# A change to a kernel

A Trainium2 kernel in raw Bass. Each change is traced through the code before it is run; then its result is given, and at the end why.

## The inputs

From the reference program:

~~~python
kernel_name = 'mk_cond_resid_d4_seqx_r4_4a1b00'
~~~

The reference program's inputs, by name, type and shape:

~~~text
x: float32 [64, 64, 1024]
itok_B_0_7: int32 [64]
itok_B_0_15: int32 [64]
itok_B_4_50: int32 [64]
itok_B_0_23: int32 [64]
L0_cond_W: float32 [1024, 1024]
L0_cond_Wr: float32 [8, 1024]
L0_cond_A: float32 [8, 16, 1024]
L0_cond_B: float32 [8, 1024, 16]
L1_cond_weights: float32 [16, 64, 64]
L2_cond_A: float32 [64, 1024, 16]
L2_cond_B: float32 [64, 16, 1024]
L3_cond_W: float32 [1024, 1024]
L3_cond_b: float32 [1024]
L3_cond_lora_As: float32 [32, 1024, 16]
L3_cond_lora_Bs: float32 [32, 16, 1024]
~~~

## The kernel

This version passes the check below. Parts that the changes do not touch are left out, as marked.

~~~python
import numpy as np
import concourse.bass as bass
from concourse import mybir
from contextlib import ExitStack
P = 128
TOKENS = 128
HALF = 512
STRASSEN = 416
S_ORDER = (0, 2, 1, 3)
def at(i, n):
    return i == n
def build(nc, x, stat, mov, a0, wr, wc, u3, u2k, d3k, bias3, lang_ids, ids, out):
    F32, F32R, I32, U32 = mybir.dt.float32, mybir.dt.float32r, mybir.dt.int32, mybir.dt.uint32
    ACT = mybir.ActivationFunctionType
    ALU = mybir.AluOpType
    TILES, _, KB, _ = x.shape
    D = KB * P
    EXPERTS = wr.shape[2]
    TB = wc.shape[1]
    BT = TOKENS // TB
    RANK = u2k.shape[3]
    BR = BT * RANK
    ER = EXPERTS * RANK
    HL = ER + EXPERTS
    MD = 2 * BR
# ... lines 26 to 28 left out
    hi, lo = 0, 1
    PASSES = ((hi, hi), (lo, hi), (hi, lo))
    M0_BLOCKS, B0_BLOCK, U2_BLOCKS = list(range(KB)), KB, list(range(KB + 1, 2 * KB + 1))
    D_CHUNKS, M3_CHUNKS = (0, 1, 2), (3, 4)
    TOGETHER, HALF_KB = 2, KB // 2
    M0_FIRST = M0_BLOCKS[HALF_KB:] + M0_BLOCKS[:HALF_KB]
    M0_BY_TWO = [s + h for s in range(HALF_KB) for h in (0, HALF_KB)]
    GROUPS = [(c, s) for c in D_CHUNKS for s in M0_FIRST + [B0_BLOCK]]
    GROUPS += [(3, s) for s in U2_BLOCKS + [B0_BLOCK] + M0_BLOCKS]
    GROUPS += [(4, s) for s in M0_BY_TWO + U2_BLOCKS + [B0_BLOCK]]
    G = len(GROUPS)
    FIRST = [min(g for g in range(G) if GROUPS[g][0] == c) for c in range(5)]
    LAST = [max(g for g in range(G) if GROUPS[g][0] == c) for c in range(5)]
    PER = HALF // RANK
    ROW = (KB + 1) * RANK
    RAW_AT, FULL = 2 * ROW, 2 * ROW + KB * RANK
    RING, BANKS = 4, 4
    STORES = 8
    SH = STRASSEN
    PL = D - 2 * SH
    PH = PL // 2
    SEGMENTS = {3: ((slice(0, PH), 0), (slice(PH, HALF), PL)), 4: ((slice(0, PH), PH), (slice(PH, HALF), PL + SH))}
    def stat_adds(g):
        return sum(GROUPS[n][1] in M0_BLOCKS for n in range(g + 1))
    def stats(g):
        return g - TOGETHER + 1
    def slot_loads(g):
        return g // RING + (1 if g % RING >= TOGETHER else 0)
    def halves(g, h):
        return h * TOGETHER + g + 1
    def piece(c, k):
        return c * KB + k
    def diagonal(c, k):
        parts = []
        for cols, first in SEGMENTS.get(c, ()):
            low, high = max(first, k * P), min(first + cols.stop - cols.start, (k + 1) * P)
            if low < high:
                parts.append((slice(cols.start + low - first, cols.start + high - first), slice(low - k * P, high - k * P)))
        return parts
    def mov_adds(c, k):
        return sum(len(diagonal(n // KB, n % KB)) for n in range(piece(c, k) + 1))
    def pieces_at(g):
        return [(c + 1, g - FIRST[c]) for c in range(4) if FIRST[c] <= g < FIRST[c] + KB]
    U3_FIRST, U3_UNITS = 1, 2 * NE3 * RANK // P
    OWN_FIRST, OWN = FIRST[3] + KB + 1, PER // 4
    def u3_at(g):
        return [g - U3_FIRST] if U3_FIRST <= g < U3_FIRST + U3_UNITS else []
    def tu_unit(g):
        c, s = GROUPS[g]
        return U3_UNITS + (c - M3_CHUNKS[0]) * KB + s - U2_BLOCKS[0]
    UNITS = U3_UNITS + 2 * KB
    def rows_stored(q):
        return sum(32 if n < U3_UNITS else 64 for n in range(q % 2, q + 1, 2))
    HL_AT = FIRST[3] + KB + 3
    M_DONE = FIRST[4] + len(M0_BLOCKS) - 1
    def combined(g):
        if FIRST[4] + 3 <= g <= FIRST[4] + KB + 1 and (g - FIRST[4]) % 2:
            return [(g - FIRST[4] - 3) // 2]
        return []
    MD_AT, P_AT, WCOLS = HL, HL + MD, HL + MD + PL
    YCOLS = MD + D
    YE = (0, MD + PL, MD + PL + SH, YCOLS)
    Y = [slice(a, b) for a, b in zip(YE, YE[1:])]
    OW = [b - a for a, b in zip(YE, YE[1:])]
    OK = [slice(MD if n == 0 else 0, OW[n]) for n in range(3)]
    OX = [slice(max(0, YE[n] - MD), YE[n + 1] - MD) for n in range(3)]
    YP, YL, YR = Y
    X0_AT, X1_AT, OWN_AT, S12_AT = [(G - 4 + n) % RING for n in range(4)]
    PAIRS = TILES // 2
    t2 = nc.dram_tensor("t2", (NE2, P, FULL), F32R, kind="Internal").ap()
    t3 = nc.dram_tensor("t3", (NE3, P, FULL), F32R, kind="Internal").ap()
    tu2 = nc.dram_tensor("tu2", (NE2, RANK, 2, D), F32R, kind="Internal").ap()
    tu3 = nc.dram_tensor("tu3", (NE3, RANK, 2, D), F32R, kind="Internal").ap()
    ctx = ExitStack()
    with ctx:
        def sb(name, shape, dt=F32):
            return ctx.enter_context(nc.sbuf_tensor(name, shape, dt))
        def pair(name, shape):
            return [sb(f"{name}_hi", shape, F32R), sb(f"{name}_lo", shape, F32R)]
        def raw_lo(name, shape):
            with nc.sbuf_tensor(f"{name}_raw", shape, F32) as raw:
                pass
            return raw, sb(f"{name}_lo", shape, F32R)
        def split_pair(name, shape):
            raw, lower = raw_lo(name, shape)
            return raw, [sb(f"{name}_hi", shape, F32R), lower]
        EVEN = 32
        sb("even_w", [P, EVEN])
        with ExitStack() as stages:
            md_a = stages.enter_context(nc.sbuf_tensor("md_a", [P, PER, 2 * ROW], F32R))
            md_b = stages.enter_context(nc.sbuf_tensor("md_b", [P, PER, 2 * ROW], F32R))
        mdst = [md_a, md_b, md_a]
        ROOM = (SH + 2 * EVEN - 1) // (2 * EVEN) * 2 * EVEN
        HALF_W = [P, HALF_KB, ROOM]
        kept_bytes = 2 * (KB * WCOLS + 3 * HALF_KB * ROOM) * 4
        gap_bytes = 8 * HALF_KB * ROOM * 4 - 2 * KB * HALF * 4
        assert (kept_bytes + gap_bytes) % (8 * EVEN) == 0
        assert 0 <= gap_bytes and 2 * PER * 2 * ROW * 4 <= kept_bytes + gap_bytes
        with ExitStack() as chunks:
            def chunk(name):
                with nc.sbuf_tensor(f"{name}_raw", [P, KB, HALF], F32) as raw:
                    pass
                lower = chunks.enter_context(nc.sbuf_tensor(f"{name}_lo", [P, KB, HALF], F32R))
                upper = chunks.enter_context(nc.sbuf_tensor(f"{name}_hi", [P, KB, HALF], F32R))
                return raw, [upper, lower]
            chunks.enter_context(nc.sbuf_tensor("before", [P, (kept_bytes + gap_bytes) // 4], F32))
            raw_b, chunk_b = chunk("chunk_b")
            raw_a, chunk_a = chunk("chunk_a")
        mraw, mchunk = [raw_a, raw_b], [chunk_a, chunk_b]
        w_raw, w = split_pair("w", [P, KB, WCOLS])
        def own(v):
            return v[:, :, 0:SH]
        def half_split(name):
            raw, both = split_pair(name, HALF_W)
            return own(raw), [own(v) for v in both]
        B11, B21, B22 = [[own(v) for v in pair(name, HALF_W)] for name in ("B11", "B21", "B22")]
        T1raw, T1 = half_split("T1")
        T2raw, T2 = half_split("T2")
        T3raw, T3 = half_split("T3")
        T4raw, T4 = half_split("T4")
        with ExitStack() as late:
            def late_sb(name, shape, dt=F32):
                return late.enter_context(nc.sbuf_tensor(name, shape, dt))
            yraw, y = [], []
            for n in range(2):
                with nc.sbuf_tensor(f"y{n}_raw", [P, YCOLS], F32) as raw:
                    pass
                yraw.append(raw)
                lower = late_sb(f"y{n}_lo", [P, YCOLS], F32R)
                y.append([late_sb(f"y{n}_hi", [P, YCOLS], F32R), lower])
            up2_wide = late_sb("up2", [P, BR + D], F32R)
            up3 = late_sb("up3", [P, D], F32R)
            outb = late_sb("outb", [P, D])
            part1 = late_sb("part1", [P, SH])
            part2 = late_sb("part2", [P, SH])
            late_bytes = (4 * YCOLS + BR + 3 * D + 2 * SH) * 4
        up2 = up2_wide[:, BR:BR + D]
        hole_a = sb("hole_a", [P, max(2 * KB * HALF, (late_bytes + 8 * EVEN - 1) // (8 * EVEN) * 2 * EVEN)])
        sraw, st = [], []
        for n in range(RING):
            if at(n, OWN_AT):
                with ExitStack() as own:
                    u2s = own.enter_context(nc.sbuf_tensor("u2s", [P, KB, 2, BT, RANK], F32R))
                    d3m = own.enter_context(nc.sbuf_tensor("d3m", [P, KB, 2, BT, RANK], F32R))
                    bias_row = own.enter_context(nc.sbuf_tensor("bias_row", [P, D], F32))
            raw, both = split_pair(f"stat{n}", [P, KB, P])
            sraw.append(raw)
            st.append(both)
        rraw, rst = [], []
        for n in range(2):
            raw, both = split_pair(f"rows{n}", [P, HALF])
            rraw.append(raw)
            rst.append(both)
        x0raw, x0, x1raw, x1 = sraw[X0_AT], st[X0_AT], sraw[X1_AT], st[X1_AT]
        upper, lower = slice(0, HALF_KB), slice(HALF_KB, KB)
        def blocks(rows):
            return rows[:, :].rearrange("p (k t) -> p k t", k=HALF_KB)
        Sraw = [sraw[S12_AT][:, upper, :], sraw[S12_AT][:, lower, :], blocks(rraw[0]), blocks(rraw[1])]
        S = [[st[S12_AT][n][:, upper, :] for n in (hi, lo)], [st[S12_AT][n][:, lower, :] for n in (hi, lo)],
             [blocks(rst[0][n]) for n in (hi, lo)], [blocks(rst[1][n]) for n in (hi, lo)]]
        A11, A12 = [v[:, upper, :] for v in x0], [v[:, lower, :] for v in x0]
        A22 = [v[:, lower, :] for v in x1]
        b03 = pair("b03", [P, YCOLS])
        mdraw = sb("mdraw", [P, 2 * BT, FULL], F32R)
        ident = sb("ident", [P, P])
        mixraw = sb("mixraw", [P, P])
        mixid, mix = zip(*[split_pair(f"mix{n}", [P, P]) for n in range(2)])
        IDS_ROWS = 32
        ids_sb = sb("ids_sb", [3 * IDS_ROWS, TILES * BT], I32)
        iota_e = sb("iota_e", [P, EXPERTS])
        rbias = sb("rbias", [P, TILES, EXPERTS])
        va = sb("va", [2 * BR, BR])
        vhi = sb("vhi", [BR, BR])
        vlo = sb("vlo", [BR, BR])
        vsum = [sb(f"vsum{n}", [BR, BR]) for n in range(2)]
        vrows = sb("vrows", [BR, BR, 2, 2], F32R)
        vturned = sb("vturned", [P, BR])
        udb = [sb(f"udb{n}", [P, BR], F32R) for n in range(3)]
        h2stack = sb("h2stack", [P, BT, RANK, 2, 2], F32R)
        h3stack = sb("h3stack", [P, BT, RANK, 2, 2], F32R)
        h2T = sb("h2T", [P, TOKENS], F32R)
        h3T = sb("h3T", [P, TOKENS], F32R)
        with ExitStack() as setup:
            lang_sb = setup.enter_context(nc.sbuf_tensor("lang_sb", [P, TILES * BT], I32))
            lang_f = setup.enter_context(nc.sbuf_tensor("lang_f", [P, TILES], F32))
        hg = sb("hg", [P, EXPERTS, RANK])
        hgT = [pair("hgTa", [P, TOKENS]), pair("hgTb", [P, TOKENS])]
        lg = sb("lg", [P, EXPERTS])
        top = sb("top", [P, 8])
        topi = sb("topi", [P, 8], U32)
        topf = sb("topf", [P, 2])
        gdiff = sb("gdiff", [P, 1])
        gexp = sb("gexp", [P, 1])
        gden = sb("gden", [P, 1])
        grec = sb("grec", [P, 1])
        gw = sb("gw", [P, 2])
        gsel = sb("gsel", [P, 2, EXPERTS])
        gates = sb("gates", [P, EXPERTS])
        def bank(name):
            return ctx.enter_context(nc.psum_tensor(name, [P, HALF], F32))
        ps_d = [bank(f"ps_d{n}") for n in range(3)]
        ps_w = bank("ps_w")
        ps_o = [bank(f"ps_o{n}") for n in range(3)]
        ps_s = bank("ps_s")
        ps_hgT, ps_h2T, ps_h3T = ps_s[:, 0:TOKENS], ps_s[:, TOKENS:2 * TOKENS], ps_s[:, 2 * TOKENS:3 * TOKENS]
        ps_ud = ps_s[0:2 * BR, 3 * TOKENS:3 * TOKENS + 2 * BR]
        ps_g = [*ps_o, ps_s]
        ps_x = ps_d[1]
        TURN_B, TURN_A = TILES - 2, TILES - 1
        up2_b, up3_b = [v[:, :, :].rearrange("p k t -> p (k t)")[:, 0:D] for v in (x0[hi], mdraw)]
        outb_b = x0raw[:, :, :].rearrange("p k t -> p (k t)")
        def plain_bank(t):
            return ps_d[0] if (t // 2 + t) % 2 == 0 else ps_d[2]
        def out_bank(turn, n):
            if at(turn, TURN_B):
                return (plain_bank(TILES - 1), plain_bank(TILES - 2), ps_x)[n]
            return ps_o[n]
        def sem(name):
            return ctx.enter_context(nc.semaphore(name))
# ... lines 248 to 271 left out
        dve_va, dve_vparts, dve_vsum, dve_vrows, dve_vturned, dve_udb = map(
            sem, ("dve_va", "dve_vparts", "dve_vsum", "dve_vrows", "dve_vturned", "dve_udb"))
# ... lines 274 to 285 left out
        CONSTS = 6
        SETS = BT + 2
        SQUARE = 32
        def pairs(step):
            step(0, False, False)
            step(1, True, False)
            for j in range(2, PAIRS - 1):
                step(j, True, True)
        def numbers(j):
            return 2 * j, 2 * j + 1, 2 * j - 2, 2 * j - 1, 2 * j - 3
        block = ctx.enter_context(nc.Block())
        @block.sync
        def _(sp):
            ids_at = ids_sb[:, :].rearrange("o (t b) -> o t b", b=BT)
            def load_stat(g):
                slot = g % RING
                if g >= RING:
                    sp.wait_ge(pe_group, g - RING + 1)
                sp.dma_start(sraw[slot][:, :, :], stat[GROUPS[g][1]]).then_inc(ld_stat[slot], 16)
            def load_piece(c, k):
                if c >= 2 and k == 0:
                    sp.wait_ge(pe_group, LAST[c - 2] + 1)
                sp.dma_start(mraw[c % 2][:, k, :], mov[c][:, k, :]).then_inc(ld_mov[c % 2][k], 16)
            def load_u3(u):
                if u >= 2:
                    sp.wait_ge(st_rows[u % 2], rows_stored(u - 2))
                rows, cols = u // 2 * P, u % 2 * HALF
                sp.dma_start(rraw[u % 2][:, :], u3[rows:rows + P, cols:cols + HALF]).then_inc(ld_u3[u % 2], 16)
            def store_rows(table, q, e, columns):
                n = P // RANK
                for part in (hi, lo):
                    for cols, first in columns:
                        rows = table[e * n:(e + 1) * n, :, part, first:first + cols.stop - cols.start].rearrange("a r c -> (a r) c")
                        sp.dma_start(rows.bitcast(F32), rst[q % 2][part][:, cols].bitcast(F32)).then_inc(st_rows[q % 2], 16)
            def store_u2(g):
                c, s = GROUPS[g]
                sp.wait_ge(dve_ev, g + 1)
                store_rows(tu2, tu_unit(g), s - U2_BLOCKS[0], SEGMENTS[c])
            def store_md(c, n):
                if n == 0:
                    sp.wait_ge(dve_ev, LAST[c] + 1)
                table, first = (t2, c * PER) if c < 2 else (t3, 0)
                own = slice(n * PER // STORES, (n + 1) * PER // STORES)
                sp.dma_start(table[first + own.start:first + own.stop, :, 0:RAW_AT].rearrange("a p f -> p a f").bitcast(F32),
                             mdst[c][:, own, :].bitcast(F32)).then_inc(st_md[c], 16)
            def store_own(n):
                first = n * OWN
                table, source, first = (t2, u2k, first) if first < NE2 else (t3, d3k, first - NE2)
                sp.dma_start(table[first:first + OWN, :, RAW_AT:FULL].bitcast(F32),
                             source[first:first + OWN].rearrange("a p k r -> a p (k r)")).then_inc(st_own, 16)
            def load_half(g, h):
                own = slice(h * HALF_KB, (h + 1) * HALF_KB)
                sp.dma_start(sraw[g][:, own, :], stat[GROUPS[g][1]][:, own, :]).then_inc(ld_half[g][h], 16)
            load_half(0, 0)
            load_piece(0, 0)
# ... lines 341 to 347 left out
            for g in range(TOGETHER, RING - 1):
                load_stat(g)
            sp.dma_start(lang_sb[:, :], lang_ids[None, :].to_broadcast([P, TILES * BT])).then_inc(ld_lang, 16)
            for which in range(3):
                own = ids[which * TILES * BT:(which + 1) * TILES * BT]
                sp.dma_start(ids_sb[which * IDS_ROWS:which * IDS_ROWS + 1, :], own[None, :]).then_inc(ld_ids, 16)
            load_piece(1, 0)
            def index(which, t, n):
                return [sp.value_load(ids_at[which * IDS_ROWS:which * IDS_ROWS + 1, t, b:b + 1], min_val=0, max_val=n - 1) for b in range(BT)]
            chosen2, chosen3 = {}, {}
            def choose(t):
                chosen2[t], chosen3[t] = index(AD2, t, NE2), index(AD3, t, NE3)
            def load_md(t):
                if not at(t, 0):
                    sp.wait_ge(pool_mb, t)
                    sp.wait_ge(pool_ud, 2 * t)
                for b in range(BT):
                    sp.dma_start(mdraw[:, b, :].bitcast(F32), t2[chosen2[t][b]].bitcast(F32)).then_inc(ld_md, 16)
                for b in range(BT):
                    sp.dma_start(mdraw[:, BT + b, :].bitcast(F32), t3[chosen3[t][b]].bitcast(F32)).then_inc(ld_md, 16)
            def load_mix(t, turn):
                chosen = index(COND, t, wc.shape[0])
                if not at(turn, 0):
                    sp.wait_ge(pool_mix, turn)
                for b in range(BT):
                    own = slice(b * TB, (b + 1) * TB)
                    sp.dma_start(mixraw[own, own], wc[chosen[b]]).then_inc(ld_mix, 16)
            def up_rows(chosen, table, up, arrived):
                for b in range(BT):
                    twice = table[chosen[b]].rearrange("r h c -> (r h) c")[:, None, :].to_broadcast([2 * RANK, 2, D])
                    sp.dma_start(up[b * 2 * BR:(b + 1) * 2 * BR, :].bitcast(F32), twice.bitcast(F32)).then_inc(arrived, 16)
            def load_up2(t):
                if not at(t, 0):
                    sp.wait_ge(pe_up2, t)
                up_rows(chosen2.pop(t), tu2, up2, ld_up2)
            def load_up3(t):
                if not at(t, 0):
                    sp.wait_ge(pe_out[2], t)
                up_rows(chosen3.pop(t), tu3, up3, ld_up3)
            def store_out(t):
                for n in range(3):
                    sp.wait_ge(dve_out[n], t + 1)
                sp.dma_start(out[t], outb[:, :]).then_inc(st_out, 16)
            def load_x0(j):
                if at(j, 0):
                    sp.wait_ge(pe_group, G - 3)
                else:
                    sp.wait_ge(pe_p[1], j)
                sp.dma_start(x0raw[:, :, :], x[2 * j]).then_inc(ld_x0, 16)
            def load_x1(j):
                if at(j, 0):
                    sp.wait_ge(pe_group, G - 2)
                else:
                    sp.wait_ge(pe_p[3], j)
                sp.dma_start(x1raw[:, :, :], x[2 * j + 1]).then_inc(ld_x1, 16)
            def load_s2(j):
                if at(j, 0):
                    sp.wait_ge(pe_group, G)
                else:
                    sp.wait_ge(pe_p[5], j)
                sp.dma_start(Sraw[1], x[2 * j][:, upper, :]).then_inc(ld_s[1], 16)
            def load_s3(j):
                if at(j, 0):
                    sp.wait_ge(st_rows[0], rows_stored(UNITS - 2))
                else:
                    sp.wait_ge(pe_p[6], j)
                sp.dma_start(Sraw[2], x[2 * j][:, upper, :]).then_inc(ld_s[2], 16)
            def load_s4(j):
                if at(j, 0):
                    sp.wait_ge(st_rows[1], rows_stored(UNITS - 1))
                else:
                    sp.wait_ge(pe_p[2], j)
                sp.dma_start(Sraw[3], x[2 * j][:, lower, :]).then_inc(ld_s[3], 16)
            for g in range(G):
# ... lines 422 to 448 left out
                if g == HL_AT - 2:
                    for made in D_CHUNKS:
                        sp.wait_ge(st_md[made], 16 * STORES)
                    sp.dma_start(w_raw[:, :, 0:ER], a0).then_inc(ld_hl, 16)
                    sp.dma_start(w_raw[:, :, ER:HL], wr).then_inc(ld_hl, 16)
            choose(1)
            load_s3(0)
# ... lines 456 to 461 left out
            sp.wait_ge(pe_group, G - 1)
            sp.dma_start(bias_row[:, :], bias3[None, :].to_broadcast([P, D])).then_inc(ld_bias, 16)
            def step(j, back, fin):
                a, b, a1, b1, b2 = numbers(j)
# ... lines 466 to 520 left out
        def _(pool):
# ... lines 522 to 531 left out
            def stat_identity(g):
                s = GROUPS[g][1]
                if s in M0_BLOCKS:
                    raw = sraw[g % RING]
                    if g < TOGETHER:
                        pool.wait_ge(ld_half[g][s // HALF_KB], 16)
                    else:
                        pool.wait_ge(ld_stat[g % RING], 16 * slot_loads(g))
                    nc.gpsimd.tensor_tensor(out=raw[:, s, :], in0=raw[:, s, :], in1=ident[:, :], op=ALU.add).then_inc(pool_stat, 1)
            def mov_identity(c, k):
                for cols, ones in diagonal(c, k):
                    own = mraw[c % 2][:, k, cols]
                    pool.wait_ge(ld_mov[c % 2][k], 16 * (c // 2 + 1))
                    nc.gpsimd.tensor_tensor(out=own, in0=own, in1=ident[:, ones], op=ALU.add).then_inc(pool_mov, 1)
            for g in range(3):
                stat_identity(g)
# ... lines 548 to 552 left out
            def place_w(t):
                pool.wait_ge(ld_md, 16 * 2 * BT * (t + 1))
                if at(t, 0):
                    for made in D_CHUNKS:
                        pool.wait_ge(st_md[made], 16 * STORES)
                else:
                    pool.wait_ge(pe_hl, t)
                for part in (hi, lo):
                    rows = mdraw[:, :, part * ROW:part * ROW + KB * RANK]
                    last = nc.gpsimd.tensor_copy(w[part][:, :, MD_AT:P_AT].rearrange("p k (q r) -> p k q r", r=RANK),
                                                 rows.rearrange("p q (k r) -> p k q r", r=RANK))
                last.then_inc(pool_md, 1)
            def place_b(t):
                if not at(t, 0):
                    pool.wait_ge(pe_xp, t)
                for part in (hi, lo):
                    rows = mdraw[:, :, part * ROW + KB * RANK:(part + 1) * ROW]
                    last = nc.gpsimd.tensor_copy(b03[part][:, 0:MD].rearrange("p (q r) -> p q r", r=RANK), rows)
                last.then_inc(pool_mb, 1)
            def ud_lo(t):
                for n, (first, dst) in enumerate(((0, u2s), (BT, d3m))):
                    raw = mdraw[:, first:first + BT, RAW_AT:FULL].bitcast(F32).rearrange("p b (k r) -> p b k r", r=RANK)
                    pool.wait_ge(act_ud, 2 * t + n + 1)
                    nc.gpsimd.tensor_tensor(out=dst[:, :, lo, :, :].rearrange("p k b r -> p b k r"), in0=raw,
                                            in1=dst[:, :, hi, :, :].rearrange("p k b r -> p b k r").bitcast(F32),
                                            op=ALU.subtract).then_inc(pool_ud, 1)
            def mix_identity(t):
                pool.wait_ge(ld_mix, 16 * BT * (t + 1))
                if t > 1:
                    pool.wait_ge(pe_mix, t - 1)
                nc.gpsimd.tensor_tensor(out=mixid[t % 2][:, :], in0=mixraw[:, :], in1=ident[:, :], op=ALU.add).then_inc(pool_mix, 1)
            def place_udb(t):
                if not at(t, 0):
                    pool.wait_ge(pe_up2, t)
                pool.wait_ge(dve_udb, t + 1)
                nc.gpsimd.tensor_copy(up2_wide[:, 0:BR], udb[t % 3][:, :]).then_inc(pool_udb, 1)
            def sums(j):
                def combine(dst, in0, in1, op):
                    nc.gpsimd.tensor_tensor(out=dst, in0=in0, in1=in1, op=op).then_inc(pool_s, 1)
# ... lines 592 to 623 left out
            def last(j):
                a, b, a1, b1, b2 = numbers(j)
                place_udb(a1)
                sums(j)
                place_w(b)
                ud_lo(b)
                mix_identity(b1)
                place_udb(b1)
                mix_identity(TURN_B)
                place_b(b)
                mix_identity(TURN_A)
# ... lines 635 to 637 left out
        def _(act):
            def round_to(dst, src):
                return nc.scalar.activation(dst, src, ACT.Copy)
            def stat_hi(g):
                if GROUPS[g][1] in M0_BLOCKS:
                    act.wait_ge(pool_stat, stat_adds(g))
                else:
                    act.wait_ge(ld_stat[g % RING], 16 * slot_loads(g))
                round_to(st[g % RING][hi][:, :, :], sraw[g % RING][:, :, :]).then_inc(act_stat, 1)
            def piece_hi(c, k):
                if diagonal(c, k):
                    act.wait_ge(pool_mov, mov_adds(c, k))
                else:
                    act.wait_ge(ld_mov[c % 2][k], 16 * (c // 2 + 1))
                round_to(mchunk[c % 2][hi][:, k, :], mraw[c % 2][:, k, :]).then_inc(act_mov, 1)
            def u3_hi(u):
                act.wait_ge(ld_u3[u % 2], 16 * (u // 2 + 1))
                round_to(rst[u % 2][hi][:, :], rraw[u % 2][:, :]).then_inc(act_u3, 1)
            def group_hi(g):
# ... lines 657 to 672 left out
                else:
# ... lines 674 to 680 left out
                    else:
                        block = T3raw[:, s, :] if s < HALF_KB else B22[hi][:, s - HALF_KB, :]
                    round_to(block, src[:, cols]).then_inc(act_ev, 1)
            def t_hi(n):
                act.wait_ge(dve_t4, n + 1)
                for raw, both in ((T1raw, T1), (T2raw, T2), (T3raw, T3), (T4raw, T4)):
                    last = round_to(both[hi][:, n, :], raw[:, n, :])
                last.then_inc(act_t, 1)
            def half_hi(g, h):
                own = slice(h * HALF_KB, (h + 1) * HALF_KB)
                if h == GROUPS[g][1] // HALF_KB:
                    act.wait_ge(pool_stat, stat_adds(g))
                else:
                    act.wait_ge(ld_half[g][h], 16)
                round_to(st[g][hi][:, own, :], sraw[g][:, own, :]).then_inc(act_half, 1)
            half_hi(0, 0)
            piece_hi(0, 0)
# ... lines 698 to 704 left out
            def x0_hi(j):
                act.wait_ge(ld_x0, 16 * (j + 1))
                round_to(x0[hi][:, :, :], x0raw[:, :, :]).then_inc(act_x0, 1)
            for g in range(G):
# ... lines 709 to 718 left out
                if g == HL_AT:
                    act.wait_ge(ld_hl, 32)
                    round_to(w[hi][:, :, 0:HL], w_raw[:, :, 0:HL]).then_inc(act_hl, 1)
            def x1_hi(j):
                act.wait_ge(ld_x1, 16 * (j + 1))
                round_to(x1[hi][:, :, :], x1raw[:, :, :]).then_inc(act_x1, 1)
            def s_hi(j):
                for n, which in enumerate(S_ORDER):
                    act.wait_ge(pool_s, 4 * j + n + 1)
                    round_to(S[which][hi], Sraw[which]).then_inc(act_s, 1)
            def ud_hi(t):
                act.wait_ge(ld_md, 16 * 2 * BT * (t + 1))
                if not at(t, 0):
                    act.wait_ge(pe_ud, t)
                for first, dst in ((0, u2s), (BT, d3m)):
                    raw = mdraw[:, first:first + BT, RAW_AT:FULL].bitcast(F32).rearrange("p b (k r) -> p b k r", r=RANK)
                    round_to(dst[:, :, hi, :, :].rearrange("p k b r -> p b k r"), raw).then_inc(act_ud, 1)
            def mix_hi(t):
                act.wait_ge(pool_mix, t + 1)
                round_to(mix[t % 2][hi][:, :], mixid[t % 2][:, :]).then_inc(act_mix, 1)
            def gate_exp(t):
                act.wait_ge(dve_diff, t + 1)
                nc.scalar.activation(gexp[:, :], gdiff[:, :], ACT.Exp).then_inc(act_exp, 1)
            def hidden(t, rows, cols):
                return out_bank(t, 0)[rows, cols][:, :, None].to_broadcast([TB, RANK, 2])
            def h2_hi(t):
                act.wait_ge(pe_h, t + 1)
                for b in range(BT):
                    rows = slice(b * TB, (b + 1) * TB)
                    last = round_to(h2stack[rows, b, :, :, 0], hidden(t, rows, slice(b * RANK, (b + 1) * RANK)))
                last.then_inc(act_h2, 1)
            def h3_hi(t):
                act.wait_ge(pe_h3, t + 1)
                for b in range(BT):
                    rows = slice(b * TB, (b + 1) * TB)
                    last = nc.scalar.activation(h3stack[rows, b, :, :, 0], hidden(t, rows, slice(BR + b * RANK, BR + (b + 1) * RANK)),
                                                ACT.Copy, scale=SCALE3)
                last.then_inc(act_h3, 1)
            def h2T_copy(t):
                act.wait_ge(pe_h2T, t + 1)
                round_to(h2T[:, :], ps_h2T).then_inc(act_h2T, 1)
            def h3T_copy(t, squares=0):
                act.wait_ge(pe_h3T, t + 1)
                if squares:
                    act.wait_ge(pe_ud, squares)
                round_to(h3T[:, :], ps_h3T).then_inc(act_h3T, 1)
            def hgT_hi(t, squares=0):
                act.wait_ge(pe_hgT, t + 1)
                if squares:
                    act.wait_ge(pe_ud, squares)
                round_to(hgT[t % 2][hi][:, :], ps_hgT).then_inc(act_hgT, 1)
            def plain_hi(t):
                act.wait_ge(pe_xp, t + 1)
                round_to(y[t % 2][hi][:, YP], plain_bank(t)[:, HL:WCOLS]).then_inc(act_yp, 1)
            x0_hi(0)
            act.wait_ge(pe_group, G - 1)
# ... lines 775 to 777 left out
            def Ra_hi(j):
                act.wait_ge(dve_Ra_raw, j + 1)
                round_to(y[0][hi][:, YR], yraw[0][:, YR]).then_inc(act_Ra, 1)
            def La_hi(j):
                act.wait_ge(dve_La_raw, j + 1)
                round_to(y[0][hi][:, YL], yraw[0][:, YL]).then_inc(act_La, 1)
            def Rb_hi(j):
                act.wait_ge(dve_Rb_raw, j + 1)
                round_to(y[1][hi][:, YR], yraw[1][:, YR]).then_inc(act_Rb, 1)
            def Lb_hi(j):
                act.wait_ge(pe_Lb, j + 1)
                round_to(y[1][hi][:, YL], ps_w[:, 0:SH]).then_inc(act_Lb, 1)
            def after_P1(j):
                act.wait_ge(pe_p[0], j + 1)
                if not at(j, 0):
                    act.wait_ge(dve_Rb_part, j)
                round_to(part1[:, :], ps_w[:, 0:SH]).then_inc(act_part, 1)
            def after_P6(j):
                act.wait_ge(pe_p[5], j + 1)
                if not at(j, 0):
                    act.wait_ge(dve_Ra_raw, j)
                round_to(part2[:, :], ps_w[:, 0:SH]).then_inc(act_part, 1)
            def after_P7(j):
                act.wait_ge(dve_La_raw, j + 1)
                act.wait_ge(pe_p[6], j + 1)
                round_to(part1[:, :], ps_w[:, 0:SH]).then_inc(act_part, 1)
            def fore(j, back, fin):
                a, b, a1, b1, b2 = numbers(j)
# ... lines 806 to 875 left out
        def _(dve):
            def rest(dst, src, rounded):
                return nc.vector.tensor_tensor(out=dst, in0=src, in1=rounded.bitcast(F32), op=ALU.subtract)
            def stat_lo(g):
                dve.wait_ge(act_stat, stats(g))
                rest(st[g % RING][lo][:, :, :], sraw[g % RING][:, :, :], st[g % RING][hi][:, :, :]).then_inc(dve_stat, 1)
            def piece_lo(c, k):
                dve.wait_ge(act_mov, piece(c, k) + 1)
                rest(mchunk[c % 2][lo][:, k, :], mraw[c % 2][:, k, :], mchunk[c % 2][hi][:, k, :]).then_inc(dve_mov, 1)
            def u3_lo(u):
                dve.wait_ge(act_u3, u + 1)
                rest(rst[u % 2][lo][:, :], rraw[u % 2][:, :], rst[u % 2][hi][:, :]).then_inc(dve_u3, 1)
            def group_lo(g):
# ... lines 889 to 902 left out
                else:
# ... lines 904 to 906 left out
                    if c == 3:
                        both = B11 if s < HALF_KB else B21
                        rest(both[lo][:, n, :], src[:, cols], both[hi][:, n, :]).then_inc(dve_ev, 1)
                    elif s < HALF_KB:
                        last.then_inc(dve_ev, 1)
# ... lines 912 to 926 left out
            def t_lo(n):
                dve.wait_ge(act_t, n + 1)
                for raw, both in ((T1raw, T1), (T2raw, T2), (T3raw, T3), (T4raw, T4)):
                    last = rest(both[lo][:, n, :], raw[:, n, :], both[hi][:, n, :])
                last.then_inc(dve_t, 1)
            def half_lo(g, h):
                own = slice(h * HALF_KB, (h + 1) * HALF_KB)
                dve.wait_ge(act_half, halves(g, h))
                rest(st[g][lo][:, own, :], sraw[g][:, own, :], st[g][hi][:, own, :]).then_inc(dve_half, 1)
            half_lo(0, 0)
            piece_lo(0, 0)
# ... lines 938 to 947 left out
            for b in range(BT):
                rows = slice(b * TB, (b + 1) * TB)
                nc.vector.tensor_copy(lang_f[rows, :], lang_at[rows, b, :]).then_inc(dve_set, 1)
            dve.wait_ge(dve_set, BT)
            nc.vector.tensor_tensor(out=rbias[:, :, :], in0=lang_f[:, :, None].to_broadcast([P, TILES, EXPERTS]),
                                    in1=iota_e[:, None, :].to_broadcast([P, TILES, EXPERTS]), op=ALU.is_equal).then_inc(dve_set, 1)
            dve.wait_ge(dve_set, BT + 1)
            nc.vector.tensor_scalar(rbias[:, :, :], rbias[:, :, :], LANG_BIAS, None, ALU.mult).then_inc(dve_set, 1)
            dve.wait_ge(dve_set, SETS)
            def x0_lo(j):
                dve.wait_ge(act_x0, j + 1)
                rest(x0[lo][:, :, :], x0raw[:, :, :], x0[hi][:, :, :]).then_inc(dve_x0, 1)
            for g in range(G):
# ... lines 961 to 972 left out
                if g == HL_AT:
                    dve.wait_ge(act_hl, 1)
                    rest(w[lo][:, :, 0:HL], w_raw[:, :, 0:HL], w[hi][:, :, 0:HL]).then_inc(dve_hl, 1)
            def gate(t):
                dve.wait_ge(pe_hl, t + 1)
# ... lines 978 to 986 left out
                dve.wait_ge(act_exp, t + 1)
                nc.vector.tensor_scalar(gden[:, :], gexp[:, :], 1.0, None, ALU.add).then_inc(dve_gden, 1)
                dve.wait_ge(dve_gden, t + 1)
                nc.vector.reciprocal(grec[:, :], gden[:, :]).then_inc(dve_grec, 1)
                dve.wait_ge(dve_grec, t + 1)
                nc.vector.tensor_scalar(gw[:, 0:1], grec[:, :], SCALE0, None, ALU.mult).then_inc(dve_gw0, 1)
                dve.wait_ge(dve_gw0, t + 1)
                nc.vector.tensor_scalar(gw[:, 1:2], gexp[:, :], gw[:, 0:1], None, ALU.mult).then_inc(dve_gw1, 1)
                dve.wait_ge(dve_gw1, t + 1)
                for j in range(2):
# ... lines 997 to 1001 left out
                nc.vector.tensor_tensor(out=hg[:, :, :], in0=plain_bank(t)[:, 0:ER].rearrange("p (e r) -> p e r", r=RANK),
                                        in1=gates[:, :, None].to_broadcast([P, EXPERTS, RANK]), op=ALU.mult).then_inc(dve_hg, 1)
            def x1_lo(j):
                dve.wait_ge(act_x1, j + 1)
                dve.wait_ge(pool_s, 4 * j + 2)
                rest(x1[lo][:, :, :], x1raw[:, :, :], x1[hi][:, :, :]).then_inc(dve_x1, 1)
            def s_lo(j, n):
                which = S_ORDER[n]
                dve.wait_ge(act_s, 4 * j + n + 1)
                if which == 0:
                    dve.wait_ge(pool_s, 4 * j + 3)
                elif which == 1:
                    dve.wait_ge(pool_s, 4 * j + 4)
                rest(S[which][lo], Sraw[which], S[which][hi]).then_inc(dve_s, 1)
            def mix_lo(t):
                dve.wait_ge(act_mix, t + 1)
                rest(mix[t % 2][lo][:, :], mixid[t % 2][:, :], mix[t % 2][hi][:, :]).then_inc(dve_mix, 1)
            def stack_lo(t, rows, b, cols, stacked, scale):
                src = out_bank(t, 0)[rows, cols][:, :, None].to_broadcast([TB, RANK, 2])
                return nc.vector.scalar_tensor_tensor(out=stacked[rows, b, :, :, 1], in0=src, scalar=scale,
                                                      in1=stacked[rows, b, :, :, 0].bitcast(F32), op0=ALU.mult,
                                                      op1=ALU.subtract)
            def h2_lo(t):
                dve.wait_ge(act_h2, t + 1)
                for b in range(BT):
                    last = stack_lo(t, slice(b * TB, (b + 1) * TB), b, slice(b * RANK, (b + 1) * RANK), h2stack, 1.0)
                last.then_inc(dve_h2, 1)
            def h3_lo(t):
                dve.wait_ge(act_h3, t + 1)
                for b in range(BT):
                    last = stack_lo(t, slice(b * TB, (b + 1) * TB), b, slice(BR + b * RANK, BR + (b + 1) * RANK), h3stack, SCALE3)
                last.then_inc(dve_h3, 1)
            def hidden_sum(t):
                dve.wait_ge(pe_ud, t + 1)
                nc.vector.tensor_copy(va[:, :], ps_ud[:, 0:BR]).then_inc(dve_va, 1)
                dve.wait_ge(dve_va, t + 1)
                for n, dst in enumerate((vhi, vlo)):
                    rows = slice(n * BR, (n + 1) * BR)
                    nc.vector.tensor_tensor(out=dst[:, :], in0=ps_ud[rows, BR:2 * BR], in1=va[rows, :], op=ALU.add).then_inc(dve_vparts, 1)
                dve.wait_ge(dve_vparts, 2 * t + 2)
                nc.vector.tensor_tensor(out=vsum[t % 2][:, :], in0=vhi[:, :], in1=vlo[:, :], op=ALU.add).then_inc(dve_vsum, 1)
            def hidden_rows(t):
                both = vsum[t % 2][:, :, None].to_broadcast([BR, BR, 2])
                dve.wait_ge(dve_vsum, t + 1)
                nc.vector.tensor_copy(vrows[:, :, hi, :], both).then_inc(dve_vrows, 1)
                dve.wait_ge(dve_vrows, 2 * t + 1)
                nc.vector.tensor_tensor(out=vrows[:, :, lo, :], in0=both, in1=vrows[:, :, hi, :].bitcast(F32),
                                        op=ALU.subtract).then_inc(dve_vrows, 1)
                dve.wait_ge(dve_vrows, 2 * t + 2)
                flat = vrows[:, :, :, :].rearrange("p r h e -> p (r h e)").bitcast(F32)
                for first in range(0, P, SQUARE):
                    last = nc.vector.transpose(vturned[first:first + SQUARE, :], flat[:, first:first + SQUARE])
                last.then_inc(dve_vturned, 1)
                dve.wait_ge(dve_vturned, t + 1)
                nc.vector.tensor_copy(udb[t % 3][:, :], vturned[:, :]).then_inc(dve_udb, 1)
            def hgT_lo(t):
                dve.wait_ge(act_hgT, t + 1)
                rest(hgT[t % 2][lo][:, :], ps_hgT, hgT[t % 2][hi][:, :]).then_inc(dve_hgT, 1)
            def plain_lo(t):
                dve.wait_ge(act_yp, t + 1)
                rest(y[t % 2][lo][:, YP], plain_bank(t)[:, HL:WCOLS], y[t % 2][hi][:, YP]).then_inc(dve_yp, 1)
            def bias_piece(turn, n, dst):
                dve.wait_ge(pe_out[n], turn + 1)
                nc.vector.tensor_tensor(out=dst[:, OX[n]], in0=out_bank(turn, n)[:, OK[n]], in1=bias_row[:, OX[n]],
                                        op=ALU.add).then_inc(dve_out[n], 1)
            def add_bias(t):
                if at(t, 0):
                    dve.wait_ge(ld_bias, 16)
                else:
                    dve.wait_ge(st_out, 16 * t)
                for n in range(3):
                    bias_piece(t, n, outb)
            def Ra_raw(j):
                dve.wait_ge(pe_Ra, j + 1)
                nc.vector.tensor_tensor(out=yraw[0][:, YR], in0=plain_bank(2 * j)[:, 0:SH], in1=part2[:, :],
                                        op=ALU.add).then_inc(dve_Ra_raw, 1)
            def Ra_lo(j):
                dve.wait_ge(act_Ra, j + 1)
                rest(y[0][lo][:, YR], yraw[0][:, YR], y[0][hi][:, YR]).then_inc(dve_Ra, 1)
            def Lb_lo(j):
                dve.wait_ge(act_Lb, j + 1)
                rest(y[1][lo][:, YL], ps_w[:, 0:SH], y[1][hi][:, YL]).then_inc(dve_Lb, 1)
            def La_raw(j):
                dve.wait_ge(pe_La, j + 1)
                dve.wait_ge(act_part, 3 * j + 1)
                nc.vector.tensor_tensor(out=yraw[0][:, YL], in0=ps_x[:, 0:SH], in1=part1[:, :],
                                        op=ALU.add).then_inc(dve_La_raw, 1)
            def La_lo(j):
                dve.wait_ge(act_La, j + 1)
                rest(y[0][lo][:, YL], yraw[0][:, YL], y[0][hi][:, YL]).then_inc(dve_La, 1)
            def Rb_raw(j):
                dve.wait_ge(pe_p[4], j + 1)
                dve.wait_ge(act_part, 3 * j + 3)
                if not at(j, 0):
                    dve.wait_ge(pe_mix, 2 * j)
                nc.vector.tensor_tensor(out=yraw[1][:, YR], in0=plain_bank(2 * j)[:, 0:SH], in1=part1[:, :],
                                        op=ALU.add).then_inc(dve_Rb_part, 1)
                dve.wait_ge(pe_Rb, j + 1)
                dve.wait_ge(dve_Rb_part, j + 1)
                nc.vector.tensor_tensor(out=yraw[1][:, YR], in0=ps_x[:, 0:SH], in1=yraw[1][:, YR],
                                        op=ALU.add).then_inc(dve_Rb_raw, 1)
            def Rb_lo(j):
                dve.wait_ge(act_Rb, j + 1)
                rest(y[1][lo][:, YR], yraw[1][:, YR], y[1][hi][:, YR]).then_inc(dve_Rb, 1)
# ... lines 1106 to 1187 left out
        def _(pe):
            WARM_UP = 14
# ... lines 1190 to 1192 left out
            def product(g, k):
                c = GROUPS[g][0]
                for m, (a, v) in enumerate(PASSES):
                    last = nc.tensor.matmul(ps_g[g % BANKS][:, :], st[g % RING][a][:, k, :], mchunk[c % 2][v][:, k, :],
                                            start=k == 0 and m == 0, stop=k == KB - 1 and m == len(PASSES) - 1)
                return last
# ... lines 1199 to 1215 left out
            def plain(t, ks):
                rows = x0 if t % 2 == 0 else x1
                for k in ks:
                    for m, (a, c) in enumerate(PASSES):
                        last = nc.tensor.matmul(plain_bank(t)[:, 0:WCOLS], rows[a][:, k, :], w[c][:, k, :],
                                                start=k == 0 and m == 0, stop=k == KB - 1 and m == len(PASSES) - 1,
                                                skip_group_check=True)
                return last
            def winograd(ps, rows, weights, first, ks=range(HALF_KB)):
                for k in ks:
                    for m, (a, c) in enumerate(PASSES):
                        last = nc.tensor.matmul(ps[:, 0:SH], rows[a][:, k, :], weights[c][:, k, :],
                                                start=first and k == 0 and m == 0, stop=k == HALF_KB - 1 and m == len(PASSES) - 1,
                                                skip_group_check=True)
                return last
            def experts(t, ps, cols, first=False):
                for m, (a, c) in enumerate(PASSES):
                    last = nc.tensor.matmul(ps, hgT[t % 2][a][:, :], b03[c][:, cols], start=first and m == 0,
                                            stop=m == len(PASSES) - 1, skip_group_check=True)
                return last
            def mixed_piece(turn, t, n, first=True):
                for m, (a, c) in enumerate(PASSES):
                    last = nc.tensor.matmul(out_bank(turn, n)[:, 0:OW[n]], mix[turn % 2][a][:, :], y[t % 2][c][:, Y[n]],
                                            start=first and m == 0, stop=m == len(PASSES) - 1, skip_group_check=True)
                return last
            def mixed(t):
                mixed_piece(t, t, 0).then_inc(pe_h, 1)
                for n in (1, 2):
                    last = mixed_piece(t, t, n)
                last.then_inc(pe_mix, 1)
            def ranks(stackT, up, turn, n, first=False):
                return nc.tensor.matmul(out_bank(turn, n)[:, OK[n]], stackT[:, :], up[:, OX[n]], start=first, stop=True,
                                        skip_group_check=True)
            def hidden_product(t):
                pe.wait_ge(pool_ud, 2 * t + 2)
                for k in range(KB):
                    last = nc.tensor.matmul(ps_ud, d3m[:, k, :, :, :].rearrange("p h b r -> p (h b r)"),
                                            u2s[:, k, :, :, :].rearrange("p h b r -> p (h b r)"), start=k == 0, stop=k == KB - 1)
                last.then_inc(pe_ud, 1)
            def gated_rows(t):
                pe.wait_ge(dve_hg, t + 1)
                nc.tensor.transpose(ps_hgT, hg[:, :, :].rearrange("p e r -> p (e r)"), ident[:, :]).then_inc(pe_hgT, 1)
            def h2_rows(t):
                pe.wait_ge(dve_h2, t + 1)
                nc.tensor.transpose(ps_h2T, h2stack[:, :, :, :, :].rearrange("p b r h e -> p (b r h e)").bitcast(F32),
                                    ident[:, :]).then_inc(pe_h2T, 1)
            def h3_rows(t):
                pe.wait_ge(dve_h3, t + 1)
                nc.tensor.transpose(ps_h3T, h3stack[:, :, :, :, :].rearrange("p b r h e -> p (b r h e)").bitcast(F32),
                                    ident[:, :]).then_inc(pe_h3T, 1)
            def hidden_ranks(turn, t):
                pe.wait_ge(dve_udb, t + 1)
                nc.tensor.matmul(out_bank(turn, 0)[:, BR:2 * BR], h2T[:, :], udb[t % 3][:, :], start=False, stop=True,
                                 skip_group_check=True).then_inc(pe_h3, 1)
            def ranks2(t):
                pe.wait_ge(act_h2T, t + 1)
                pe.wait_ge(ld_up2, 16 * BT * (t + 1))
                pe.wait_ge(pool_udb, t + 1)
                nc.tensor.matmul(ps_o[0][:, BR:OW[0]], h2T[:, :], up2_wide[:, 0:OW[0] - BR], start=False, stop=True,
                                 skip_group_check=True).then_inc(pe_h3, 1)
                for n in (1, 2):
                    last = ranks(h2T, up2, t, n)
                last.then_inc(pe_up2, 1)
            def ranks3(t):
                pe.wait_ge(act_h3T, t + 1)
                pe.wait_ge(ld_up3, 16 * BT * (t + 1))
                for n in range(3):
                    ranks(h3T, up3, t, n).then_inc(pe_out[n], 1)
            def y_ready(t):
                pe.wait_ge(dve_mix, t + 1)
                pe.wait_ge(dve_yp, t + 1)
                pe.wait_ge(dve_La if at(t % 2, 0) else dve_Lb, t // 2 + 1)
                pe.wait_ge(dve_Ra if at(t % 2, 0) else dve_Rb, t // 2 + 1)
            def fore(j, back, fin):
# ... lines 1290 to 1345 left out
                pe.wait_ge(pool_mb, a + 1)
                experts(a, plain_bank(a)[:, HL:WCOLS], YP).then_inc(pe_xp, 1)
                experts(a, ps_x[:, 0:SH], YL).then_inc(pe_La, 1)
            def step(j, back, fin):
                a, b, a1, b1, b2 = numbers(j)
# ... lines 1351 to 1368 left out
                pe.wait_ge(pool_mb, b + 1)
                experts(b, plain_bank(b)[:, HL:WCOLS], YP).then_inc(pe_xp, 1)
                pe.wait_ge(dve_La_raw, j + 1)
                experts(b, ps_x[:, 0:SH], YR, True).then_inc(pe_Rb, 1)
                pe.wait_ge(act_part, 3 * j + 3)
                winograd(ps_w, A22, T4, False).then_inc(pe_p[3], 1)
                experts(b, ps_w[:, 0:SH], YL).then_inc(pe_Lb, 1)
                if back:
                    h2_rows(b1)
                pe.wait_ge(dve_Rb_part, j + 1)
                pe.wait_ge(dve_s, 4 * j + 4)
                winograd(plain_bank(a), S[3], B22, False).then_inc(pe_p[2], 1)
                experts(a, plain_bank(a)[:, 0:SH], YR).then_inc(pe_Ra, 1)
                if back:
                    ranks2(b1)
            def last(j):
# ... lines 1385 to 1398 left out
                pe.wait_ge(pool_mb, b + 1)
                experts(b, plain_bank(b)[:, HL:WCOLS], YP).then_inc(pe_xp, 1)
                pe.wait_ge(dve_La_raw, j + 1)
                experts(b, ps_x[:, 0:SH], YR, True).then_inc(pe_Rb, 1)
                pe.wait_ge(dve_yp, a + 1)
                winograd(plain_bank(a), S[0], T1, True, front)
# ... lines 1405 to 1415 left out
                h2_rows(TURN_B)
                experts(a, plain_bank(a)[:, 0:SH], YR).then_inc(pe_Ra, 1)
                pe.wait_ge(dve_mix, TURN_A + 1)
                pe.wait_ge(dve_out[0], TURN_B)
# ... lines 1420 to 1462 left out
def kernel(x, itok_B_0_7, itok_B_0_15, itok_B_4_50, itok_B_0_23, L0_cond_W, L0_cond_Wr, L0_cond_A, L0_cond_B,
# ... lines 1464 to 1466 left out
    def a(v):
        return np.asarray(v)
    def contiguous(v):
        return np.ascontiguousarray(v)
    B, S, D = x.shape
    KB, TILES = D // P, B * S // TOKENS
    def by_block(m):
        m = a(m)
        m = m.reshape(m.shape[:-2] + (KB, P, m.shape[-1]))
        return contiguous(np.swapaxes(m, -3, -2))
    def cut(m, n):
        m = by_block(m)
        return contiguous(np.moveaxis(m.reshape(P, KB, -1, n), 2, 0))
    E, R, _ = L0_cond_A.shape
# ... lines 1481 to 1504 left out
    args = [nc.dram_tensor(n, v.shape, mybir.dt.from_np(v.dtype), kind="ExternalInput").ap() for n, v in arrays.items()]
    out = nc.dram_tensor("out", (TILES, TOKENS, D), mybir.dt.float32, kind="ExternalOutput").ap()
# ... lines 1507 to 1510 left out
~~~

## The check

Each version is built for the chip and then run in the instruction-level simulator with its race detector on. The run must end, and the outputs must be finite and agree with the reference within bounds. A version can fail by a data race, a semaphore race, a deadlock, NaN or inf, wrong values, a read of memory that it has not written, or a refusal by the build. The simulator fills memory that was never written with NaN and refuses most reads of bytes that still belong to an earlier tile.

## Change 1, to the kernel above

~~~diff
--- before.py
+++ after.py
@@ -120,7 +120,8 @@
         mdst = [md_a, md_b, md_a]
         ROOM = (SH + 2 * EVEN - 1) // (2 * EVEN) * 2 * EVEN
         HALF_W = [P, HALF_KB, ROOM]
-        kept_bytes = 2 * (KB * WCOLS + 3 * HALF_KB * ROOM) * 4
+        W_ROOM = (WCOLS + 2 * EVEN - 1) // (2 * EVEN) * 2 * EVEN
+        kept_bytes = 2 * (KB * W_ROOM + 3 * HALF_KB * ROOM) * 4
         gap_bytes = 8 * HALF_KB * ROOM * 4 - 2 * KB * HALF * 4
         assert (kept_bytes + gap_bytes) % (8 * EVEN) == 0
         assert 0 <= gap_bytes and 2 * PER * 2 * ROW * 4 <= kept_bytes + gap_bytes
@@ -135,12 +136,21 @@
             raw_b, chunk_b = chunk("chunk_b")
             raw_a, chunk_a = chunk("chunk_a")
         mraw, mchunk = [raw_a, raw_b], [chunk_a, chunk_b]
-        w_raw, w = split_pair("w", [P, KB, WCOLS])
-        def own(v):
-            return v[:, :, 0:SH]
+        def own(v, cols=SH):
+            return v[:, :, 0:cols]
+        w_raw, w = split_pair("w", [P, KB, W_ROOM])
+        w_raw, w = own(w_raw, WCOLS), [own(v, WCOLS) for v in w]
         def half_split(name):
             raw, both = split_pair(name, HALF_W)
             return own(raw), [own(v) for v in both]
+        SPARE = 13
+        with ExitStack() as spare:
+            spare_f32 = spare.enter_context(nc.sbuf_tensor("spare_f32", [P, SPARE, ROOM], F32))
+        with ExitStack() as spare:
+            spare_f32r = spare.enter_context(nc.sbuf_tensor("spare_f32r", [P, SPARE, ROOM], F32R))
+        assert ROOM - SH == BR
+        def small(n, rows):
+            return spare_f32[0:rows, n, SH:ROOM]
         B11, B21, B22 = [[own(v) for v in pair(name, HALF_W)] for name in ("B11", "B21", "B22")]
         T1raw, T1 = half_split("T1")
         T2raw, T2 = half_split("T2")
@@ -197,13 +207,10 @@
         ids_sb = sb("ids_sb", [3 * IDS_ROWS, TILES * BT], I32)
         iota_e = sb("iota_e", [P, EXPERTS])
         rbias = sb("rbias", [P, TILES, EXPERTS])
-        va = sb("va", [2 * BR, BR])
-        vhi = sb("vhi", [BR, BR])
-        vlo = sb("vlo", [BR, BR])
-        vsum = [sb(f"vsum{n}", [BR, BR]) for n in range(2)]
-        vrows = sb("vrows", [BR, BR, 2, 2], F32R)
-        vturned = sb("vturned", [P, BR])
-        udb = [sb(f"udb{n}", [P, BR], F32R) for n in range(3)]
+        va, vhi, vlo, vturned = small(0, 2 * BR), small(1, BR), small(2, BR), small(3, P)
+        vsum = [small(4 + n, BR) for n in range(2)]
+        udb = [spare_f32r[:, 6 + n, SH:ROOM] for n in range(3)]
+        vrows = [v[0:BR, 9:13, SH:ROOM] for v in (spare_f32, spare_f32r)]
         h2stack = sb("h2stack", [P, BT, RANK, 2, 2], F32R)
         h3stack = sb("h3stack", [P, BT, RANK, 2, 2], F32R)
         h2T = sb("h2T", [P, TOKENS], F32R)
@@ -1041,16 +1048,17 @@
                 dve.wait_ge(dve_vparts, 2 * t + 2)
                 nc.vector.tensor_tensor(out=vsum[t % 2][:, :], in0=vhi[:, :], in1=vlo[:, :], op=ALU.add).then_inc(dve_vsum, 1)
             def hidden_rows(t):
-                both = vsum[t % 2][:, :, None].to_broadcast([BR, BR, 2])
+                squares = P // SQUARE
+                both = vsum[t % 2].rearrange("p (s r) -> p s r", s=squares)[:, :, :, None].to_broadcast([BR, squares, BR // squares, 2])
+                raw, rows = [v.rearrange("p s (r h e) -> p s r h e", h=2, e=2) for v in vrows]
                 dve.wait_ge(dve_vsum, t + 1)
-                nc.vector.tensor_copy(vrows[:, :, hi, :], both).then_inc(dve_vrows, 1)
+                nc.vector.tensor_copy(rows[:, :, :, hi, :], both).then_inc(dve_vrows, 1)
                 dve.wait_ge(dve_vrows, 2 * t + 1)
-                nc.vector.tensor_tensor(out=vrows[:, :, lo, :], in0=both, in1=vrows[:, :, hi, :].bitcast(F32),
+                nc.vector.tensor_tensor(out=rows[:, :, :, lo, :], in0=both, in1=raw[:, :, :, hi, :],
                                         op=ALU.subtract).then_inc(dve_vrows, 1)
                 dve.wait_ge(dve_vrows, 2 * t + 2)
-                flat = vrows[:, :, :, :].rearrange("p r h e -> p (r h e)").bitcast(F32)
-                for first in range(0, P, SQUARE):
-                    last = nc.vector.transpose(vturned[first:first + SQUARE, :], flat[:, first:first + SQUARE])
+                for n in range(squares):
+                    last = nc.vector.transpose(vturned[n * SQUARE:(n + 1) * SQUARE, :], vrows[0][:, n, :])
                 last.then_inc(dve_vturned, 1)
                 dve.wait_ge(dve_vturned, t + 1)
                 nc.vector.tensor_copy(udb[t % 3][:, :], vturned[:, :]).then_inc(dve_udb, 1)
~~~

### Trace

1. The hunks, in order.
- Hunk 1: adds `W_ROOM` (`WCOLS` rounded up to a multiple of 64) and sizes `kept_bytes` with it. Touches `before`, the places of `chunk_a`, `chunk_b`, and both asserts.
- Hunk 2: `w_raw`, `w` become `[P, KB, W_ROOM]`, cut back to `WCOLS` by `own`. Adds `spare_f32` and `spare_f32r`, each `[P, 13, ROOM]`, freed at once, before `B11`.
- Hunk 3: `va`, `vhi`, `vlo`, `vturned`, `vsum`, `udb`, `vrows` move into columns `SH:ROOM` of rows 0 to 12 of the spare tensors.
- Hunk 4: `hidden_rows` is rewritten for `vrows` as a pair of views. `dve_vsum`, `dve_vrows`, `dve_vturned`, `dve_udb` keep their counts.

2. The numbers. `ROOM` = (416 + 63) // 64 × 64 = 448, so the assert `ROOM - SH == BR` asks for `BR` = 32. The passing code fixes it: `flat` has `BR` × 2 × 2 columns and is cut over `range(0, P, SQUARE)`, so 4 × `BR` = 128. The assert holds. `MD` = 64. `OW[0]` = `MD + PL` must fit a bank of 512, `Sraw[2]` views `HALF` columns as `HALF_KB` blocks of 128 tokens, so `HALF_KB` = 4, `KB` = 8, `D` = 1024, `PL` = 192. `ps_hgT` has at most 128 partitions and `hgT` is read over 128, so `ER` = 128. `WCOLS` = 128 + `EXPERTS` + 64 + 192 = 384 + `EXPERTS`. For any `EXPERTS` from 1 to 64, `W_ROOM` = 448.

3. The asserts on bytes. `kept_bytes` = 2 × (8 × 448 + 12 × 448) × 4 = 71680. `gap_bytes` = 8 × 4 × 448 × 4 − 2 × 8 × 512 × 4 = 57344 − 32768 = 24576. The sum 96256 is 376 × 256, so the first assert holds. The second compares against a sum that only grew.

4. Do the overlays still line up? `before` covers 96256 bytes from the end of `even_w`. The lasting tensors from that point are `w` (2 × 14336), `B11`, `B21`, `B22` (6 × 7168) and `T1` to `T4` (8 × 7168): 28672 + 43008 + 57344 = 129024. That equals 96256 + 32768, the end of `chunk_b`. So `late` and `hole_a` start where `chunk_a` starts, as `gap_bytes` intends, and the T tensors keep their offsets relative to `chunk_b`.

5. Space. With 8 experts `w` grows by 2 × 8 × 56 × 4 = 3584 bytes. The removed tensors give back 128 × 9 + 512 = 1664 bytes before padding. The growth is about 2 KiB; the full total needs `NE2`, `NE3` and `RANK` from lines left out and is not formed.

6. What lies under the spare tensors? Both open at the address where `B11_hi` is then placed, and span 13 × 448 × 4 = 23296 bytes. Rows 0 to 3 are `B11_hi`, rows 4 to 7 `B11_lo`, rows 8 to 11 `B21_hi`, row 12 is row 0 of `B21_lo`. Every B tensor is used through `own(v)`, columns 0:416. The small buffers use columns 416:448 only. The matmul in `winograd` reads `weights[c][:, k, :]` of the cut view, and `group_lo` writes `both[lo][:, n, :]` of it. No byte is shared with live B data.

7. Do the small buffers meet each other? Rows: `va` 0, `vhi` 1, `vlo` 2, `vturned` 3, `vsum` 4 and 5, `udb` 6, 7, 8, `vrows` 9 to 12. All distinct; the highest, 12, is below `SPARE`.

8. Do they meet `md_a` or `md_b` in time? With `RANK` = 16, `PER` = 32 and `2 * ROW` = 288, each is 36864 bytes. The spare starts 28672 bytes in and ends at 51968, so it lies over both. The stores in `store_md` read those bytes. The first writer of a small buffer is `hidden_sum(0)`, after `dve.wait_ge(pe_ud, t + 1)`. `hidden_product` waits `pool_ud >= 2`, `ud_lo` waits `act_ud`, and `ud_hi(0)` waits `ld_md`. `load_md(0)` reads `t2` and `t3`, and the sync queue executes `sp.wait_ge(st_md[made], 16 * STORES)` for all three chunks at `g == HL_AT - 2`, before the tile steps. The call of `load_md(0)` is in lines left out; since it gathers what those stores write, the chain from `st_md` to `va` follows the data. The suspected race closes there. `before` is never accessed.

9. Who writes each moved buffer under its name before the first read? `va`: copy from `ps_ud`, read as `va[rows, :]` after `dve_va`. `vhi`, `vlo`: written, read after `dve_vparts >= 2t + 2`. `vsum[t % 2]`: read after `dve_vsum`. `vturned`: four transposes cover partitions 0 to 127, read after `dve_vturned`. All of these are written and read as `spare_f32`. `udb` is written and read as `spare_f32r`, by `place_udb` and `hidden_ranks` after `dve_udb >= t + 1`.

10. `vrows` has two names. `raw, rows` unpack as `spare_f32` view, `spare_f32r` view. The first instruction is `nc.vector.tensor_copy(rows[:, :, :, hi, :], both)`, a write under `spare_f32r`. The second reads `in1=raw[:, :, :, hi, :]` under `spare_f32`. The old line read the same tensor through `.bitcast(F32)`. Is rows 9 to 12, columns 416:448, ever written as `spare_f32`? `small` is called only with n from 0 to 5, and no other line names `spare_f32`. The transposes repeat this: `vrows[0][:, n, :]` is `spare_f32`, while both halves were written as `spare_f32r`.

11. How the passing code treats such aliases. In `raw_lo` the raw name is written by a DMA or add and read as raw; `rest` then writes the lo name, and every later read is of lo. `rest` reads the rounded value by `rounded.bitcast(F32)` on the same tensor. No printed line writes under one name and reads under another. At t = 0 the read of `raw[:, :, :, hi, :]` meets bytes whose last writer is the tensor `spare_f32r`, which is a read of bytes that belong to another tile, and the simulator refuses it.

12. The arithmetic, apart from the names. Old column index: r × 4 + h × 2 + e, block n holds r from 8n to 8n + 7. New: s = n, r' in 0 to 7, column r' × 4 + h × 2 + e, fed from `vsum` column 8s + r'. For n = 0, 1 and 3 the blocks carry r = 0 to 7, 8 to 15 and 24 to 31, the same as before. The wait `dve_vrows >= 2t + 1` orders the copy before the subtract, so no race is present.

13. Legality. `rows[:, :, :, hi, :]` has free dims 4, 8, 2, and `both` has the same with a step of 0 last: three free dims each. Both inputs of the subtract start at partition 0. The transpose source is 32 × 32 fp32, contiguous. `udb` starts at a 4-byte multiple and feeds the matmul as F32R with 32 columns. The cut `w` views keep their indices: `MD_AT:P_AT` and `0:HL` lie below `WCOLS`, and `plain` streams `WCOLS` ≤ 512 columns.

14. Weighing. Layout, asserts, waits and values hold. The one fault is certain on every schedule: the first `hidden_rows` call reads `spare_f32` bytes that were written only as `spare_f32r`. A refusal for space is possible earlier, at build, but the growth is small. The version is expected to build and then stop at the subtract in `hidden_rows(0)` on a read of another tile's bytes.

Verdict before the run: it reads memory that it has not written, or goes out of bounds (chance of passing: 22 in 100).

### Result

The version read memory that it had not written, or went out of bounds.

~~~text
RuntimeError: Attempt to read data for sbuf tensor spare_f32 (id: 19) accessed memory that's potentially conflicting with
  - spare_f32r (line 150, 
~~~

## Trying a fix

Steps 10 and 11 found this: the message, cut after `line 150`, refuses a read of `spare_f32` (id 19) over bytes of `spare_f32r`. The subtract and the transposes both make that read. Both must read the written tensor through `.bitcast(F32)`, so `vrows` needs one name.

~~~diff
--- before.py
+++ after.py
@@ -211,5 +211,5 @@
         vsum = [small(4 + n, BR) for n in range(2)]
         udb = [spare_f32r[:, 6 + n, SH:ROOM] for n in range(3)]
-        vrows = [v[0:BR, 9:13, SH:ROOM] for v in (spare_f32, spare_f32r)]
+        vrows = spare_f32r[0:BR, 9:13, SH:ROOM]
         h2stack = sb("h2stack", [P, BT, RANK, 2, 2], F32R)
         h3stack = sb("h3stack", [P, BT, RANK, 2, 2], F32R)
@@ -1051,13 +1051,13 @@
                 squares = P // SQUARE
                 both = vsum[t % 2].rearrange("p (s r) -> p s r", s=squares)[:, :, :, None].to_broadcast([BR, squares, BR // squares, 2])
-                raw, rows = [v.rearrange("p s (r h e) -> p s r h e", h=2, e=2) for v in vrows]
+                rows = vrows.rearrange("p s (r h e) -> p s r h e", h=2, e=2)
                 dve.wait_ge(dve_vsum, t + 1)
                 nc.vector.tensor_copy(rows[:, :, :, hi, :], both).then_inc(dve_vrows, 1)
                 dve.wait_ge(dve_vrows, 2 * t + 1)
-                nc.vector.tensor_tensor(out=rows[:, :, :, lo, :], in0=both, in1=raw[:, :, :, hi, :],
+                nc.vector.tensor_tensor(out=rows[:, :, :, lo, :], in0=both, in1=rows[:, :, :, hi, :].bitcast(F32),
                                         op=ALU.subtract).then_inc(dve_vrows, 1)
                 dve.wait_ge(dve_vrows, 2 * t + 2)
                 for n in range(squares):
-                    last = nc.vector.transpose(vturned[n * SQUARE:(n + 1) * SQUARE, :], vrows[0][:, n, :])
+                    last = nc.vector.transpose(vturned[n * SQUARE:(n + 1) * SQUARE, :], vrows[:, n, :].bitcast(F32))
                 last.then_inc(dve_vturned, 1)
                 dve.wait_ge(dve_vturned, t + 1)
~~~

Every write and read of rows 9 to 12 now goes through `spare_f32r`, and the other small buffers already keep one name each. Addresses, space and semaphore counts stay as they were. The risks are `.bitcast(F32)` on a sliced view with a row step of 448, which resembles the passing `mdraw` views, and a conflict with `B21_hi` or `md_a` in left-out lines that the first stop hid. Both look small. Chance of passing: 87 in 100.

The patched version passed the check.

The run confirms that the layout builds and that `.bitcast(F32)` on these views passes; it was not run on a chip. The patch only quiets the check: the same bytes are read after the same waits. It gives up only the second view. "Both must read" is too strong: writing through `spare_f32`, with the view cast to F32R so that the copy still rounds, should also give one name (not run). "Every write and read of rows 9 to 12" holds for columns `SH:ROOM` alone; `B21` uses the rest.

## Why change 1 failed

The rule that decides the case comes from the check and the message: most reads under one tensor of bytes last written under another are refused, the subtract's here among them. Before the change `vrows` was a tensor with bytes of its own, read in both places through `.bitcast(F32)`, so writer and reader shared one name.

Only the checker objects: both names share one address, so on a chip these reads would return the bytes just written, ordered by the waits on `dve_vrows` (not run).

The trace in hindsight. Steps 10 and 11 decided it. Step 10's "no other line names `spare_f32`" is false: the `vrows` line names it too, but that view is only read, so the conclusion stands. Step 11's "No printed line writes under one name and reads under another" speaks of the passing code and holds for its printed lines. Its "written by a DMA or add" is too narrow: `group_hi` writes `T3raw` by `round_to`. Step 5 took 8 experts without deriving it; `ER` = 128 with `RANK` = 16 gives that number. Step 5 is false in saying that the total needs `NE2` and `NE3`: no printed SBUF shape uses them, while `TILES` sizes `ids_sb` and `rbias`. Step 8 rested on left-out lines for the call of `load_md(0)` and guessed `RANK` = 16; the printed `up[b * 2 * BR:(b + 1) * 2 * BR, :]`, filled by 4 × `RANK` rows, supports it. Step 6 did not see the left-out writes of `group_hi`. The patched version keeps this layout and passed, so the space doubt of steps 5 and 14 and the overlay of step 8 raise nothing in the check.

To carry over. When a change lays two SBUF tensors over the same bytes, of different dtype or not, check for each buffer that the name under which it is read is the name under which it was last written. A second dtype of the same data is read by `.bitcast` on the written tensor.
